# Semaphores of the query-bias preparation on the vector engine: names, counts and the sync-queue wait that uses them

A Trainium2 kernel in raw Bass, reviewed for correctness before it was run.

## The reference

~~~python
import numpy as np
import jax
import jax.numpy as jnp
def _softmax(x, axis=-1):
    return jax.nn.softmax(x, axis=axis)
def _gelu(x):
    return jax.nn.gelu(x, approximate=True)
def _silu(x):
    return jax.nn.silu(x)
def _sigmoid(x):
    return jax.nn.sigmoid(x)
def _layernorm(x, axis=-1, eps=1e-05):
    m = jnp.mean(x, axis=axis, keepdims=True)
    v = jnp.var(x, axis=axis, keepdims=True)
    return (x - m) / jnp.sqrt(v + eps)
def _scatter_add(tgt, idx, src, axis=0):
    return tgt.at[idx].add(src)
def _segment_sum(src, seg, n):
    return jax.ops.segment_sum(src, seg, n)
kernel_name = 'mk_xattn_seq_d2_seqx_r2_52002c'
def setup_inputs(seed: int=0):
    np.random.seed(seed)
    _w = jnp.asarray
    def _rec_inputs():
        import jax
        import jax.numpy as jnp
        _rk = jax.random.key(seed)
        x = -0.0005207 + 1.001 * jax.random.normal(jax.random.fold_in(_rk, 1), (2, 2048, 512), jnp.float32)
        _lenS = 2048 - jax.random.randint(jax.random.fold_in(_rk, 7), (2,), 0, max(1, 2048 // 4) + 1, jnp.int32)
        _lenS2 = 77 - jax.random.randint(jax.random.fold_in(_rk, 8), (2,), 0, max(1, 77 // 4) + 1, jnp.int32)
        _ctx_1024P = jax.random.normal(jax.random.fold_in(_rk, 11), (2, 16, 512), jnp.float32)
        _ctx_1024c = jax.random.dirichlet(jax.random.fold_in(_rk, 511), 0.3 * jnp.ones((16,), jnp.float32), (2, 77))
        _ctx_1024t = jnp.einsum('bsk,bkd->bsd', _ctx_1024c, _ctx_1024P)
        _ctx_1024t = _ctx_1024t * jax.lax.rsqrt(jnp.mean(jnp.square(_ctx_1024t)) + 1e-12) * 0.953939
        ctx_1024 = 4.13588e-05 + 0.999923 * (_ctx_1024t + 0.3 * jax.random.normal(jax.random.fold_in(_rk, 611), (2, 77, 512), jnp.float32))
        itok_S_0_4092 = jax.random.randint(jax.random.fold_in(_rk, 12), (2048,), 0, 4093, jnp.int32)
        return (x, ctx_1024, itok_S_0_4092)
    x, ctx_1024, itok_S_0_4092 = _rec_inputs()
    def _L0_xattn_setup():
        import jax, jax.numpy as jnp
        import numpy as np
        B, Q, K, D, H = (2, 512, 2048, 512, 16)
        DH = D // H
        LN_EPS = 1e-05
        def char_aware_mask(wb, cb, q_len, k_len):
            ws, we = (wb[:-1], wb[1:])
            nW = ws.shape[0]
            cs = cb[ws]
            ce = cb[we - 1]
            q = jnp.arange(q_len)
            i = jnp.clip(jnp.searchsorted(wb, q, side='right') - 1, 0, nW - 1)
            valid = (q >= ws[i]) & (q < we[i])
            j = jnp.arange(k_len)[None, :]
            in_char = (j >= cs[i][:, None]) & (j < ce[i][:, None])
            ps = ws[jnp.maximum(i - 1, 0)]
            in_prev = (i > 0)[:, None] & (j >= ps[:, None]) & (j < ws[i][:, None])
            ns = we[i]
            ne = wb[jnp.minimum(i + 2, nW)]
            in_next = (i < nW - 1)[:, None] & (j >= ns[:, None]) & (j < ne[:, None])
            return (valid[:, None] & (in_char | in_prev | in_next)).astype(jnp.float32)
        key = jax.random.key(seed)
        ks = jax.random.split(key, 10)
        queries = jax.random.normal(ks[0], (B, Q, D), jnp.float32)
        keys = jax.random.normal(ks[1], (B, K, D), jnp.float32)
        values = jax.random.normal(ks[2], (B, K, D), jnp.float32)
        word_boundaries = jnp.arange(0, Q + 1, 8, dtype=jnp.int32)
        char_boundaries = jnp.sort(jax.random.randint(ks[3], (Q,), 0, K + 1, dtype=jnp.int32))
        s = 0.02
        ln_gamma = jnp.ones((D,), jnp.float32)
        ln_beta = jnp.zeros((D,), jnp.float32)
        in_proj_w = jax.random.normal(ks[4], (3 * D, D), jnp.float32) * s
        in_proj_b = jnp.zeros((3 * D,), jnp.float32)
        out_w = jax.random.normal(ks[5], (D, D), jnp.float32) * s
        out_b = jnp.zeros((D,), jnp.float32)
        return dict(queries=queries, keys=keys, values=values, word_boundaries=word_boundaries, char_boundaries=char_boundaries, ln_gamma=ln_gamma, ln_beta=ln_beta, in_proj_w=in_proj_w, in_proj_b=in_proj_b, out_w=out_w, out_b=out_b)
    _L0_xattn_all = _L0_xattn_setup()
    _L0_xattn_in = {k: v for k, v in _L0_xattn_all.items() if k in ('word_boundaries', 'ln_gamma', 'ln_beta', 'in_proj_w', 'in_proj_b', 'out_w', 'out_b')}
    del _L0_xattn_all
    def _L1_xattn_setup():
        import jax, jax.numpy as jnp
        import numpy as np
        MODEL_DIM = 512
        NUM_HEADS = 8
        B, L = (16, 1024)
        key = jax.random.key(seed)
        ks = jax.random.split(key, 12)
        s = 1.0 / np.sqrt(MODEL_DIM)
        d = MODEL_DIM
        return {'query': jax.random.normal(ks[0], (B, L, d), jnp.float32), 'key_': jax.random.normal(ks[1], (B, L, d), jnp.float32), 'value': jax.random.normal(ks[2], (B, L, d), jnp.float32), 'Wq': jax.random.uniform(ks[3], (d, d), jnp.float32, -s, s), 'bq': jax.random.uniform(ks[4], (d,), jnp.float32, -s, s), 'Wk': jax.random.uniform(ks[5], (d, d), jnp.float32, -s, s), 'bk': jax.random.uniform(ks[6], (d,), jnp.float32, -s, s), 'Wv': jax.random.uniform(ks[7], (d, d), jnp.float32, -s, s), 'bv': jax.random.uniform(ks[8], (d,), jnp.float32, -s, s), 'Wo': jax.random.uniform(ks[9], (d, d), jnp.float32, -s, s), 'bo': jax.random.uniform(ks[10], (d,), jnp.float32, -s, s)}
    _L1_xattn_all = _L1_xattn_setup()
    _L1_xattn_in = {k: v for k, v in _L1_xattn_all.items() if k in ('Wq', 'bq', 'Wk', 'bk', 'Wv', 'bv', 'Wo', 'bo')}
    del _L1_xattn_all
    return {'x': x, 'ctx_1024': ctx_1024, 'itok_S_0_4092': itok_S_0_4092, 'L0_xattn_word_boundaries': _L0_xattn_in['word_boundaries'], 'L0_xattn_ln_gamma': _L0_xattn_in['ln_gamma'], 'L0_xattn_ln_beta': _L0_xattn_in['ln_beta'], 'L0_xattn_in_proj_w': _L0_xattn_in['in_proj_w'], 'L0_xattn_in_proj_b': _L0_xattn_in['in_proj_b'], 'L0_xattn_out_w': _L0_xattn_in['out_w'], 'L0_xattn_out_b': _L0_xattn_in['out_b'], 'L1_xattn_Wq': _L1_xattn_in['Wq'], 'L1_xattn_bq': _L1_xattn_in['bq'], 'L1_xattn_Wk': _L1_xattn_in['Wk'], 'L1_xattn_bk': _L1_xattn_in['bk'], 'L1_xattn_Wv': _L1_xattn_in['Wv'], 'L1_xattn_bv': _L1_xattn_in['bv'], 'L1_xattn_Wo': _L1_xattn_in['Wo'], 'L1_xattn_bo': _L1_xattn_in['bo']}
def reference(x, ctx_1024, itok_S_0_4092, L0_xattn_word_boundaries, L0_xattn_ln_gamma, L0_xattn_ln_beta, L0_xattn_in_proj_w, L0_xattn_in_proj_b, L0_xattn_out_w, L0_xattn_out_b, L1_xattn_Wq, L1_xattn_bq, L1_xattn_Wk, L1_xattn_bk, L1_xattn_Wv, L1_xattn_bv, L1_xattn_Wo, L1_xattn_bo):
    import jax
    import jax.numpy as jnp
    def _L0_xattn_ref(queries, keys, values, word_boundaries, char_boundaries, ln_gamma, ln_beta, in_proj_w, in_proj_b, out_w, out_b):
        import jax, jax.numpy as jnp
        import numpy as np
        B, Q, K, D, H = (2, 512, 2048, 512, 16)
        DH = D // H
        LN_EPS = 1e-05
        def char_aware_mask(wb, cb, q_len, k_len):
            ws, we = (wb[:-1], wb[1:])
            nW = ws.shape[0]
            cs = cb[ws]
            ce = cb[we - 1]
            q = jnp.arange(q_len)
            i = jnp.clip(jnp.searchsorted(wb, q, side='right') - 1, 0, nW - 1)
            valid = (q >= ws[i]) & (q < we[i])
            j = jnp.arange(k_len)[None, :]
            in_char = (j >= cs[i][:, None]) & (j < ce[i][:, None])
            ps = ws[jnp.maximum(i - 1, 0)]
            in_prev = (i > 0)[:, None] & (j >= ps[:, None]) & (j < ws[i][:, None])
            ns = we[i]
            ne = wb[jnp.minimum(i + 2, nW)]
            in_next = (i < nW - 1)[:, None] & (j >= ns[:, None]) & (j < ne[:, None])
            return (valid[:, None] & (in_char | in_prev | in_next)).astype(jnp.float32)
        b, q_len, d = queries.shape
        k_len = keys.shape[1]
        mask = char_aware_mask(word_boundaries, char_boundaries, q_len, k_len)
        mu = jnp.mean(queries, axis=-1, keepdims=True)
        var = jnp.var(queries, axis=-1, keepdims=True)
        x = (queries - mu) * jax.lax.rsqrt(var + LN_EPS) * ln_gamma + ln_beta
        wq, wk, wv = jnp.split(in_proj_w, 3, axis=0)
        bq, bk, bv = jnp.split(in_proj_b, 3)
        qh = (x @ wq.T + bq).reshape(b, q_len, H, DH)
        kh = (keys @ wk.T + bk).reshape(b, k_len, H, DH)
        vh = (values @ wv.T + bv).reshape(b, k_len, H, DH)
        scale = 1.0 / jnp.sqrt(jnp.asarray(DH, queries.dtype))
        scores = jnp.einsum('bqhd,bkhd->bhqk', qh * scale, kh) + mask[None, None]
        attn = jax.nn.softmax(scores, axis=-1)
        ctx = jnp.einsum('bhqk,bkhd->bqhd', attn, vh).reshape(b, q_len, d)
        out = ctx @ out_w.T + out_b
        return queries + out
    def _L1_xattn_ref(query, key_, value, Wq, bq, Wk, bk, Wv, bv, Wo, bo):
        import jax, jax.numpy as jnp
        import numpy as np
        MODEL_DIM = 512
        NUM_HEADS = 8
        B, L = (16, 1024)
        residual = query
        q = jnp.einsum('bld,de->ble', query, Wq) + bq
        k = jnp.einsum('bld,de->ble', key_, Wk) + bk
        v = jnp.einsum('bld,de->ble', value, Wv) + bv
        scale = (MODEL_DIM // NUM_HEADS) ** (-0.5)
        attn = jnp.einsum('bqd,bkd->bqk', q, k) * scale
        attn = jax.nn.softmax(attn, axis=-1)
        ctx = jnp.einsum('bqk,bkd->bqd', attn, v)
        out = jnp.einsum('bld,de->ble', ctx, Wo) + bo
        return residual + out
    x = _L0_xattn_ref(x, ctx_1024, ctx_1024, L0_xattn_word_boundaries, itok_S_0_4092, L0_xattn_ln_gamma, L0_xattn_ln_beta, L0_xattn_in_proj_w, L0_xattn_in_proj_b, L0_xattn_out_w, L0_xattn_out_b)
    x = _L1_xattn_ref(x, ctx_1024, ctx_1024, L1_xattn_Wq, L1_xattn_bq, L1_xattn_Wk, L1_xattn_bk, L1_xattn_Wv, L1_xattn_bv, L1_xattn_Wo, L1_xattn_bo)
    return x
_drawn_inputs = setup_inputs
def setup_inputs(seed=0):
    import zlib
    import numpy as np
    out = dict(_drawn_inputs(seed))
    spreads = {'L0_xattn_ln_gamma': (1.0, 0.6),
     'L0_xattn_ln_beta': (0.0, 0.8),
     'L0_xattn_in_proj_b': (0.0, 0.1),
     'L0_xattn_out_b': (0.0, 0.1)}
    factors = {'L1_xattn_bq': 8.0, 'L1_xattn_bk': 8.0, 'L1_xattn_bv': 4.008}
    for name, (base, spread) in spreads.items():
        noise = np.random.default_rng([zlib.crc32(name.encode()), seed]).standard_normal(out[name].shape)
        drawn = base * np.exp(spread * noise) if base else spread * noise
        out[name] = jnp.asarray(drawn.astype(out[name].dtype))
    for name, factor in factors.items():
        out[name] = (out[name] * factor).astype(out[name].dtype)
    return out
~~~

## The kernel before

This version passed the check below.

Parts that the change does not touch are left out, as marked.

~~~python
from contextlib import ExitStack
import concourse.bass as bass
from concourse import mybir
ALU = mybir.AluOpType
ACT = mybir.ActivationFunctionType
AX = mybir.AxisListType
F32 = mybir.dt.float32
F32R = mybir.dt.float32r
F16 = mybir.dt.float16
BF16 = mybir.dt.bfloat16
I32 = mybir.dt.int32
P = 128
EPS = 1e-5
def two_cross_attentions(
    nc: bass.Bass,
    x: bass.AP,
    ctx_in: bass.AP,
    char_bounds: bass.AP,
    word_bounds: bass.AP,
    gamma: bass.AP,
    beta: bass.AP,
    w_in: bass.AP,
# ... lines 23 to 34 left out
):
    B, S, D = x.shape
    J = ctx_in.shape[1]
    H = 16
    DH = D // H
    KT = D // P
    HPT = P // DH
    W = word_bounds.shape[0] - 1
    T = 512
    SUB = T // P
    QT = S // T
    NT = B * QT
    NCB = char_bounds.shape[0]
    CC = NCB // P
    SCALE0 = float(DH) ** -0.5
    SCALE1 = float(D // 8) ** -0.5
    GJ = HPT * J
    BJ = B * J
    NV = 9
    AHEAD = 2
    NPROB = HPT + AHEAD
# ... lines 56 to 58 left out
    with ExitStack() as ctx:
        def sem(name):
            return ctx.enter_context(nc.semaphore(name))
        def keep(name, shape, dt):
            return ctx.enter_context(nc.sbuf_tensor(name, shape, dt))
# ... lines 64 to 81 left out
        ident = keep("ident", [P, P], F32)
        q_bias = keep("q_bias", [P, KT], F32)
        bv_cols = keep("bv_cols", [P, KT], F32)
        tok = keep("tok", [W, T], F16)
        wlo = keep("wlo", [W, 1], F32)
        whi = keep("whi", [W, 1], F32)
        banks = ctx.enter_context(nc.psum_tensor("banks", [P, 8, 512], F32))
        bank = [banks[:, i, :] for i in range(8)]
        xs = [keep(f"x{i}", [P, SUB, D], F32) for i in range(2)]
        att = keep("att", [P, 2, T], F32)
        stats = keep("stats", [P, SUB, 6], F32)
        mean = [keep(f"mean{i}", [P, SUB], F32) for i in range(2)]
# ... lines 94 to 98 left out
        with ExitStack() as prep:
            def tmp(name, shape, dt):
                return prep.enter_context(nc.sbuf_tensor(name, shape, dt))
            ones = tmp("ones", [P, P], F32)
            vcols = tmp("vcols", [P, NV * KT], F32)
            w_in_sb = tmp("w_in_sb", [P, 3 * KT, D], F32)
            wo1_sb = w_in_sb[:, 0:KT, :]
            wk1_sb = w_in_sb[:, KT:2 * KT, :]
            w_out_sb = tmp("w_out_sb", [P, KT, D], F32)
            wq1_sb = tmp("wq1_sb", [P, KT, D], F32)
# ... lines 109 to 111 left out
            with ExitStack() as early:
                ctx_sb = early.enter_context(nc.sbuf_tensor("ctx_sb", [J, B, D], F32))
# ... lines 114 to 120 left out
            m_f = tmp("m_f", [P, KT, B, J], F32)
            v1T = tmp("v1T", [P, KT, BJ], F32)
            w2_f = tmp("w2_f", [P, KT, B, J], F32)
            vrows = tmp("vrows", [NV * KT, P], F32)
            gs = tmp("gs", [P, KT], F32)
            cb_i = tmp("cb_i", [CC, P], I32)
            cb_f = tmp("cb_f", [CC, P], F32)
            cb_c = tmp("cb_c", [P, CC], BF16)
            wb_i = tmp("wb_i", [P, W + 1], I32)
            wb32 = tmp("wb32", [P, W + 1], F32)
            widx = tmp("widx", [P, 2 * W], F32)
            widx2 = tmp("widx2", [P, 2 * W], F32)
            kcol = tmp("kcol", [P, CC], F32)
            wcol_i = tmp("wcol_i", [W, 4], I32)
            wcol = tmp("wcol", [W, 4], F32)
            ce_cs = tmp("ce_cs", [P, 1], F32)
            act_mark = tmp("act_mark", [P, 1], F32)
            beta_rows = tmp("beta_rows", [P, D], F32)
            p1ones = tmp("p1ones", [P, 2], F32)
            dve_mark = tmp("dve_mark", [P, 1], F32)
            cend = tmp("cend", [W, 1], F32)
            ge = tmp("ge", [W, 3, J], F32)
            rng = tmp("rng", [W, 3, J], F32)
            wT0 = tmp("wT0", [P, KT, D], F32)
            ctxT0 = tmp("ctxT0", [P, KT, BJ], F32)
            v0T = tmp("v0T", [P, KT, BJ], F32)
        with ExitStack() as last_only:
            rd_last = last_only.enter_context(nc.sbuf_tensor("rd_last", [P, 2, T], F32))
        zT_hi = keep("zT_hi", [P, KT, T], F32R)
        zT_lo = keep("zT_lo", [P, KT, T], F32R)
        q_hi = keep("q_hi", [P, KT, T], F32R)
        q_lo = keep("q_lo", [P, KT, T], F32R)
        qstack = keep("qstack", [P, H, T], F32R)
        onehot = keep("onehot", [P, T], F32R)
        with ExitStack() as heads_only:
            prob = heads_only.enter_context(nc.sbuf_tensor("prob", [J, NPROB, T], F32))
        assert NPROB == 6
        begun = keep("begun", [W, T], F32)
        rd = keep("rd", [P, T], F32)
        s1t = keep("s1t", [J, T], F32)
        p1T_hi = keep("p1T_hi", [J + 2, T], F32R)
        p1T_lo = keep("p1T_lo", [J + 2, T], F32R)
        mrows = keep("mrows", [2 * H, T], F32)
        s1z = keep("s1z", [J, 2, T], F32)
        attT_hi = keep("attT_hi", [P, KT, T], F32R)
        with ExitStack() as z_only:
            z = z_only.enter_context(nc.sbuf_tensor("z", [P, SUB, D], F32))
        attT_lo = keep("attT_lo", [P, KT, T], F32R)
        p1 = keep("p1", [P, SUB, J + 2], F32)
        sc1 = p1[:, :, 0:J]
        sc1b = keep("sc1b", [P, SUB, J], F32)
        mx = sc1b[:, :, 0:H]
        mx_hr = sc1b[:, :, H:2 * H].bitcast(F32R)
        mx2 = keep("mx2", [P, SUB, 2 * H], F32)
        nmax1 = keep("nmax1", [P, SUB], F32)
        sum1 = keep("sum1", [P, SUB], F32)
        rsum1 = keep("rsum1", [P, SUB], F32)
        e1 = sc1b
        s_vec = sem("s_vec")
        s_word = sem("s_word")
        s_ctx = sem("s_ctx")
        s_wq = sem("s_wq")
        s_wk = sem("s_wk")
        s_wv = sem("s_wv")
        s_w1 = [sem(f"s_w1_{i}") for i in range(5)]
        s_bias1 = sem("s_bias1")
        s_kstack = sem("s_kstack")
        const_ready = sem("const_ready")
        job_done = sem("job_done")
        act_took = sem("act_took")
        dve_took = sem("dve_took")
        pool_step = sem("pool_step")
        cb_ready = sem("cb_ready")
        gs_ready = sem("gs_ready")
        hi_done = sem("hi_done")
        wo_split = sem("wo_split")
        prep_lo = sem("prep_lo")
        qb_step = sem("qb_step")
        qb_step2 = sem("qb_step2")
        wq_split = sem("wq_split")
        k_split = sem("k_split")
        kdiag_done = sem("kdiag_done")
        v0T_done = sem("v0T_done")
        v0T_ready = sem("v0T_ready")
        v0_done = sem("v0_done")
        v0_ready = sem("v0_ready")
        prep_step = sem("prep_step")
        bq1_ready = sem("bq1_ready")
        pick_ready = sem("pick_ready")
        act_prepared = sem("act_prepared")
        dve_prepared = sem("dve_prepared")
        x_loaded = [[sem(f"x_loaded{i}_{sub}") for sub in range(SUB)] for i in range(2)]
        x_stored = [sem(f"x_stored{sub}") for sub in range(SUB)]
        stack_loaded = sem("stack_loaded")
        step = sem("step")
        veps_ready = sem("veps_ready")
        rstd_ready = sem("rstd_ready")
        z_ready = sem("z_ready")
        z_turned = sem("z_turned")
        zhi_ready = sem("zhi_ready")
        zlo_ready = sem("zlo_ready")
        q_done = sem("q_done")
        qhi_ready = sem("qhi_ready")
        qlo_ready = sem("qlo_ready")
        s1z_done = sem("s1z_done")
        s1z_ready = sem("s1z_ready")
        maxs_done = sem("maxs_done")
        max_taken = sem("max_taken")
        mx_ready = sem("mx_ready")
        mx_turned = sem("mx_turned")
        mrows_ready = sem("mrows_ready")
        mrows_spread = [sem(f"mrows_spread{i}") for i in range(2)]
        pads_ready = sem("pads_ready")
        rd_ready = sem("rd_ready")
        onehot_ready = sem("onehot_ready")
        scores_done = sem("scores_done")
        prob_ready = sem("prob_ready")
        group_used = sem("group_used")
        att_ready = sem("att_ready")
        atthi_ready = sem("atthi_ready")
        attlo_ready = sem("attlo_ready")
        s1a_done = sem("s1a_done")
        s1a_ready = sem("s1a_ready")
        s1_turned = sem("s1_turned")
        nmax1_ready = sem("nmax1_ready")
        e1_ready = sem("e1_ready")
        p1_ready = sem("p1_ready")
        p1_turned = sem("p1_turned")
        p1Thi_ready = sem("p1Thi_ready")
        p1Tlo_ready = sem("p1Tlo_ready")
        out_done = sem("out_done")
        out_ready = sem("out_ready")
        def at(t, per, c):
            return t * per + c
        JCTX = 0
        JWK = JCTX + 2
        JV = JWK + KT
        JK = JV + 1
        JWQ = JK + KT
        JWQ1 = JWQ + KT
        JK1 = JWQ1 + KT
        JM = JK1 + KT
        JV1 = JM + KT
        JP = JV1 + KT
        JWO = JP + 1
        JVWT = JWO + KT
        JVW = JVWT + KT
        JW2 = JVW + B
        JCOL = JW2 + KT
        JC = JCOL + 1
        JWV = JC + 1
        NJ = JWV + KT
        assert JV % 2 == 0
        ACT_JOBS = (NJ + 1) // 2
        NCONST = 8 + KT + 2 * B
        SCORE_BANKS = [(0, 1, 7)[h % 3] for h in range(H - HPT)] + [0, 1] * (HPT // 2)
        TURN_BANKS = (7, 7, 0, 1)
        MAX_BANKS = (2, 7, 0, 1)
        V_BQ, V_BK, V_GAMMA, V_BETA, V_BOUT, V_BQ1, V_BK1, V_BV1, V_BV = range(NV)
        def taken(eng, n):
            if n % 2 == 0:
                eng.wait_ge(act_took, n // 2 + 1)
            else:
                eng.wait_ge(dve_took, n // 2 + 1)
        def vcol(v, k):
            return vcols[:, v * KT + k:v * KT + k + 1]
        block = ctx.enter_context(nc.Block())
        @block.sync
        def _(sp):
            w_in_v = w_in.rearrange("(t p) d -> p t d", p=P)
            def rows(dst, src, signal):
                sp.dma_start(dst[:, :, :], src.rearrange("(t p) d -> p t d", p=P)).then_inc(signal, 16)
            sp.dma_start(ctx_sb[:, :, :], ctx_in.rearrange("b j d -> j b d")).then_inc(s_ctx, 16)
            sp.dma_start(w_in_sb[:, KT:2 * KT, :], w_in_v[:, KT:2 * KT, :]).then_inc(s_wk, 16)
            vecs = [b_in[0:D], b_in[D:2 * D], gamma, beta, b_out, bq1, bk1, bv1, b_in[2 * D:3 * D]]
            for n, v in enumerate(vecs):
                sp.dma_start(vrows[n * KT:(n + 1) * KT, :], v.rearrange("(k p) -> k p", p=P)).then_inc(s_vec, 16)
            sp.dma_start(cb_i[:, :], char_bounds.rearrange("(c p) -> c p", p=P)).then_inc(s_vec, 16)
            sp.dma_start(w_in_sb[:, 0:KT, :], w_in_v[:, 0:KT, :]).then_inc(s_wq, 16)
            sp.dma_start(beta_rows[:, :], beta.rearrange("(o d) -> o d", o=1).broadcast_to([P, D])).then_inc(s_wq, 16)
            rows(wq1_sb, wq1, s_w1[0])
            wb = word_bounds.rearrange("(w o) -> w o", o=1)
            with nc.allow_non_contiguous_dma(reason="65 word boundaries, one per partition"):
                for dst, src in (((0, W, 0), (0, W)), ((0, W, 1), (1, W + 1)),
                                 ((0, 1, 2), (0, 1)), ((1, W, 2), (0, W - 1)),
                                 ((0, W - 1, 3), (2, W + 1)), ((W - 1, W, 3), (W, W + 1))):
                    sp.dma_start(wcol_i[dst[0]:dst[1], dst[2]:dst[2] + 1], wb[src[0]:src[1], :]).then_inc(s_word, 16)
            sp.dma_start(wb_i[:, :], word_bounds.rearrange("(o w) -> o w", o=1).broadcast_to([P, W + 1])).then_inc(s_word, 16)
            sp.wait_ge(job_done, JWK + KT)
            rows(wk1_sb, wk1, s_w1[1])
            for sub in range(SUB):
                sp.dma_start(xs[0][:, sub, :], x_t[0, 0, :, sub]).then_inc(x_loaded[0][sub], 16)
            rows(wv1_sb, wv1, s_w1[2])
            rows(w_out_sb, w_out, s_w1[3])
            sp.wait_ge(job_done, JWQ + KT)
            sp.wait_ge(qb_step, KT)
            rows(wo1_sb, wo1, s_w1[4])
            sp.dma_start(w_in_sb[:, 2 * KT:3 * KT, :], w_in_v[:, 2 * KT:3 * KT, :]).then_inc(s_wv, 16)
            sp.wait_ge(k_split, 1)
            for slot, src in enumerate((kT_hi, kT_hi, kT_lo)):
                for a in range(HPT):
                    for b in range(B):
                        sp.dma_start(kstack[DH * slot:DH * (slot + 1), b, a::HPT, :].bitcast(F32),
                                     src[DH * a:DH * (a + 1), :, b, :].bitcast(F32)).then_inc(s_kstack, 16)
            sp.wait_ge(job_done, JM + KT)
            for b in range(B):
                sp.dma_start(vw1[J:J + 1, b, :], bo1.rearrange("(o d) -> o d", o=1)).then_inc(s_bias1, 16)
                sp.dma_start(vw1[J + 1:J + 2, b, :], b_out.rearrange("(o d) -> o d", o=1)).then_inc(s_bias1, 16)
            for sub in range(SUB):
                sp.dma_start(xs[1][:, sub, :], x_t[1, 0, :, sub]).then_inc(x_loaded[1][sub], 16)
            def load(t_prev, q, s):
                for sub in range(SUB):
                    sp.wait_ge(x_stored[sub], at(t_prev, 16, 16))
                    sp.dma_start(xs[s][:, sub, :], x_t[s, q, :, sub]).then_inc(x_loaded[s][sub], 16)
            def stack(t, halves=1):
                ks = KT // halves
                for k0 in range(0, KT, ks):
                    sp.wait_ge(qlo_ready, at(t, KT, k0 + ks))
                    sp.wait_ge(qhi_ready, at(t, KT, k0 + ks))
                    for slot, src in enumerate((q_hi, q_lo, q_hi)):
                        for a in range(HPT):
                            sp.dma_start(qstack[DH * slot:DH * (slot + 1), a + k0 * HPT:(k0 + ks) * HPT:HPT, :].bitcast(F32),
                                         src[DH * a:DH * (a + 1), k0:k0 + ks, :].bitcast(F32))\
                              .then_inc(stack_loaded, 16)
            def spread_max(t):
                sp.wait_ge(mrows_ready, at(t, 1, 1))
                for i in range(2):
                    sp.dma_start(qstack[96:P, i * H // 2:(i + 1) * H // 2, :].bitcast(F32),
                                 mrows[:, :].unsqueeze(1).broadcast_to([2 * H, H // 2, T])).then_inc(mrows_spread[i], 16)
            def store(t, q, s):
                for sub in range(SUB):
                    sp.wait_ge(out_ready, at(t, SUB, SUB + sub + 1))
                    sp.dma_start(out_t[s, q, :, sub], xs[s][:, sub, :]).then_inc(x_stored[sub], 16)
            stack(0, halves=2)
            spread_max(0)
            def tile(t, q, s, more=True, loads=True):
                if more:
                    stack(t + 1)
                    spread_max(t + 1)
                store(t, q, s)
                if loads:
                    load(t, q + 1, s)
            with sp.Fori(0, QT - 1) as i:
                for s in range(2):
                    tile(2 * i + s, i, s)
            for s in range(2):
                tile(NT - 2 + s, QT - 1, s, more=s == 0, loads=False)
            for sub in range(SUB):
                sp.wait_ge(x_stored[sub], 16 * NT)
        @block.gpsimd
        def _(pool):
            n = 0
            def link(ins):
                nonlocal n
                n += 1
                ins.then_inc(pool_step, 1)
                pool.wait_ge(pool_step, n)
            consts = 0
            def ready(ins):
                nonlocal consts
                consts += 1
                ins.then_inc(const_ready, 1)
                pool.wait_ge(const_ready, consts)
            link(pool.memset(ident[:, :], 0.0))
            ready(pool.affine_select(out=ident[:, :], in_=ident[:, :], compare_op=ALU.not_equal, fill=1.0, base=0,
                                     pattern=[[-1, P]], channel_multiplier=1))
            ready(pool.memset(ones[:, :], 1.0))
            ready(pool.memset(kdiag_lo[:, :, :, :].bitcast(F32), 0.0))
            ready(pool.memset(kdiag_hi[:, :, :, :].bitcast(F32), 0.0))
            ready(pool.iota(tok[:, :], pattern=[[1, T]], base=0, channel_multiplier=0,
                      allow_small_or_imprecise_dtypes=True))
            ready(pool.iota(kcol[:, :], pattern=[[P, CC]], base=0, channel_multiplier=1,
                      allow_small_or_imprecise_dtypes=True))
# ... lines 394 to 414 left out
            with pool.Fori(0, NT - 1) as t:
                root(t + 1)
                for g in range(KT - 1):
                    pool.wait_ge(atthi_ready, at(t, KT, g + 1))
                    pool.tensor_tensor(attT_lo[:, g, :], att[:, g % 2, :], attT_hi[:, g, :],
                                       ALU.subtract).then_inc(attlo_ready, 1)
        @block.tensor
        def _(pe):
# ... lines 423 to 449 left out
            for k in range(KT):
                turn_weight(JWK, w_in_sb, KT, k)
            pe.wait_ge(s_vec, 16 * (NV + 1))
            b = job(JV)
# ... lines 454 to 461 left out
            for k in range(KT):
                turn_weight(JWQ, w_in_sb, 0, k)
            pe.wait_ge(s_w1[0], 16)
            for k in range(KT):
# ... lines 466 to 513 left out
            for k in range(KT):
                turn_weight(JWV, w_in_sb, 2 * KT, k)
            def turn_z(t, sub, z_part=None):
                pe.wait_ge(z_ready, at(t, SUB, sub + 1))
# ... lines 518 to 649 left out
            taken(pe, NJ - 1 - (NJ - 1 - 7) % 8)
            turn_z(0, 0, att[:, 0])
            for n in range(NJ - 8, NJ):
                taken(pe, n)
            v0_transposed(0)
            turn_z(0, 1, att[:, 1])
            turn_z(0, 2, att[:, 0])
            turn_z(0, 3, att[:, 1])
            v0_transposed(1)
            pe.wait_ge(act_prepared, 1)
# ... lines 660 to 754 left out
        def _(act):
# ... lines 756 to 820 left out
            def q_high(t, s, before=None):
                for m in range(KT):
# ... lines 823 to 825 left out
                    act.activation(q_hi[:, m, :], bank[m % 3][:, :], ACT.Identity,
                                   bias=q_bias[:, m:m + 1]).then_inc(qhi_ready, 1)
                act.wait_ge(s1z_done, at(t, 1, 1))
                act.activation(s1z[:, s, :], bank[1][0:J, :], ACT.Copy).then_inc(s1z_ready, 1)
# ... lines 830 to 832 left out
            def att_high(t, g):
                act.wait_ge(att_ready, at(t, KT, g + 1))
                act.activation(attT_hi[:, g, :], att[:, g % 2, :], ACT.Copy).then_inc(atthi_ready, 1)
            act.wait_ge(s_kstack, 16 * 3 * HPT * B)
            act.wait_ge(dve_prepared, 1)
# ... lines 838 to 882 left out
        def _(dve):
# ... lines 884 to 889 left out
            def take(n):
                dve.wait_ge(job_done, n + 1)
                dst, src, bias, factor = takes(n)
                if bias is not None:
                    dve.tensor_scalar(dst, src, bias, None, ALU.add).then_inc(dve_took, 1)
                elif factor is not None:
                    dve.tensor_scalar(dst, src, factor, None, ALU.mult).then_inc(dve_took, 1)
                else:
                    dve.tensor_copy(dst, src).then_inc(dve_took, 1)
# ... lines 899 to 910 left out
            def normalise(t, q, s):
# ... lines 912 to 916 left out
                own(ins)
                even, odd = stats[:, :, 0:3], stats[:, :, 3:6]
                count(dve.tensor_tensor(mean[s][:, :], even[:, :, 1], odd[:, :, 1], ALU.add))
                count(dve.tensor_tensor(mdiff[:, :], even[:, :, 1], odd[:, :, 1], ALU.subtract))
                own(dve.tensor_tensor(veps[:, :], even[:, :, 2], odd[:, :, 2], ALU.add))
                count(dve.tensor_scalar(mean[s][:, :], mean[s][:, :], 0.5, None, ALU.mult))
                count(dve.tensor_tensor(mdiff[:, :], mdiff[:, :], mdiff[:, :], ALU.mult))
                own(dve.tensor_scalar(veps[:, :], veps[:, :], 1.0 / D, EPS, ALU.mult, ALU.add))
                dve.scalar_tensor_tensor(out=veps[:, :], in0=mdiff[:, :], scalar=0.25, in1=veps[:, :],
                                         op0=ALU.mult, op1=ALU.add).then_inc(veps_ready, 1)
                dve.wait_ge(rstd_ready, at(t, 1, 1))
                own(dve.reciprocal(std[s][:, :], rstd[:, :]))
            def z_part(t, s, sub, dst=None):
                dve.tensor_scalar(z[:, sub, :] if dst is None else dst, xs[s][:, sub, :], mean[s][:, sub:sub + 1], rstd[:, sub:sub + 1],
                                  ALU.subtract, ALU.mult).then_inc(z_ready, 1)
            def z_low(t, sub):
                dve.wait_ge(zhi_ready, at(t, SUB, sub + 1))
                part = slice(sub * P, (sub + 1) * P)
                dve.tensor_tensor(zT_lo[:, :, part], bank[TURN_BANKS[sub]][:, :].rearrange("p (k c) -> p k c", k=KT),
                                  zT_hi[:, :, part], ALU.subtract).then_inc(zlo_ready, 1)
            def q_low(t, m):
                dve.wait_ge(qhi_ready, at(t, KT, m + 1))
                dve.scalar_tensor_tensor(out=q_lo[:, m, :], in0=bank[m % 3][:, :], scalar=q_bias[:, m:m + 1],
                                         in1=q_hi[:, m, :], op0=ALU.add, op1=ALU.subtract).then_inc(qlo_ready, 1)
            def take_max(t, us=range(SUB * KT)):
                for u in us:
                    sub, g = u // KT, u % KT
                    dve.wait_ge(maxs_done, at(t, SUB * KT, u + 1))
                    dve.tensor_reduce(mx[:, sub, g * HPT:(g + 1) * HPT],
                                      bank[MAX_BANKS[u % KT]][:, 0:GJ].rearrange("p (a j) -> p a j", a=HPT), AX.X,
                                      ALU.max).then_inc(max_taken, 1)
            def split_max(t):
                dve.wait_ge(max_taken, at(t, SUB * KT, SUB * KT))
                own(dve.tensor_copy(mx_hr, mx))
                own(dve.tensor_copy(mx2[:, :, 0:H], mx_hr))
                dve.tensor_tensor(mx2[:, :, H:2 * H], mx, mx_hr, ALU.subtract).then_inc(mx_ready, 1)
            def one_hot():
                own(dve.tensor_scalar(begun[:, :], tok[:, :], wlo[:, :], None, ALU.is_ge))
                dve.scalar_tensor_tensor(out=onehot[0:W, :], in0=tok[:, :], scalar=whi[:, :], in1=begun[:, :],
                                         op0=ALU.is_lt, op1=ALU.mult).then_inc(onehot_ready, 1)
            def invert(t):
                dve.wait_ge(group_used, at(t, KT, KT))
                dve.reciprocal(rd[:, :], bank[2][:, :]).then_inc(rd_ready, 1)
            def divide_last(t, g):
                if g == KT - 1:
                    att_low(t, g - 1)
                dve.wait_ge(group_used, at(t, KT, g + 1))
                dve.reciprocal(rd_last[:, g % 2, :], bank[2][:, :]).then_inc(rd_ready, 1)
                dve.wait_ge(rd_ready, at(t, 1, g + 1))
                if g >= 2:
                    dve.wait_ge(attlo_ready, at(t, KT, g - 1))
                dve.tensor_tensor(att[:, g % 2, :], bank[3 + g][:, :], rd_last[:, g % 2, :], ALU.mult).then_inc(att_ready, 1)
                if g in (1, 2):
                    att_low(t, g - 1)
            def divide(t, g):
                own(dve.stream_shuffle(att[:, g % 2, :], rd[:, :], [g] * DH))
                dve.tensor_tensor(att[:, g % 2, :], bank[3 + g][:, :], att[:, g % 2, :], ALU.mult).then_inc(att_ready, 1)
            def att_low(t, g):
                dve.wait_ge(atthi_ready, at(t, KT, g + 1))
                dve.tensor_tensor(attT_lo[:, g, :], att[:, g % 2, :], attT_hi[:, g, :],
                                  ALU.subtract).then_inc(attlo_ready, 1)
            def take_all(j0, j1):
                for n in range(j0 + 1 - j0 % 2, j1, 2):
                    take(n)
            def pick_chunks(c0, c1):
                for c in range(c0, c1):
                    dve.tensor_scalar(pick[:, c, :], widx[:, :], kcol[:, c:c + 1], None, ALU.is_equal)\
                       .then_inc(pick_ready, 1)
            take_all(JCTX, JV)
            dve.wait_ge(s_vec, 16 * (NV + 1))
            dve.tensor_scalar(cb_f[:, :], cb_i[:, :], 0, J, ALU.max, ALU.min).then_inc(cb_ready, 1)
            taken(dve, JV)
            dve.tensor_copy(bv_cols[:, :], vcols[:, V_BV * KT:(V_BV + 1) * KT]).then_inc(prep_lo, 1)
            dve.tensor_scalar(gs[:, :], vcols[:, V_GAMMA * KT:(V_GAMMA + 1) * KT], SCALE0, None,
                              ALU.mult).then_inc(gs_ready, 1)
            dve.wait_ge(s_wq, 32)
            for m in range(KT):
                dve.tensor_tensor(att[:, m % 2, :], w_in_sb[:, m, :], beta_rows[:, :], ALU.mult).then_inc(qb_step, 1)
                if m % 2:
                    take(JK + m - JK % 2)
                    dve.wait_ge(qb_step, m + 1)
                    dve.tensor_reduce(q_bias[:, m - 1:m + 1], att[:, :, :], AX.X, ALU.add).then_inc(qb_step2, 1)
                    dve.wait_ge(qb_step2, m // 2 + 1)
            link(dve.tensor_tensor(q_bias[:, :], q_bias[:, :], vcols[:, V_BQ * KT:(V_BQ + 1) * KT], ALU.add))
            link(dve.tensor_scalar(q_bias[:, :], q_bias[:, :], SCALE0, None, ALU.mult))
            dve.wait_ge(hi_done, 1)
            dve.tensor_tensor(kT_lo[:, :, :, :], kT[:, :, :, :], kT_hi[:, :, :, :], ALU.subtract).then_inc(k_split, 1)
            take_all(JWQ, JWQ1)
            take_all(JWQ1, JM)
            dve.wait_ge(gs_ready, 1)
            for k in range(KT):
                dve.wait_ge(hi_done, 2 + k)
                dve.scalar_tensor_tensor(out=wqT_lo[:, k, :], in0=wT0[:, k, :], scalar=gs[:, k:k + 1],
                                         in1=wqT_hi[:, k, :], op0=ALU.mult, op1=ALU.subtract).then_inc(wq_split, 1)
            dve.wait_ge(const_ready, 6)
            dve.wait_ge(s_word, 16 * 7)
            link(dve.tensor_copy(wb32[:, :], wb_i[:, :]))
            dve.tensor_copy(widx[:, 0:W], wb32[:, 0:W])
            link(dve.tensor_scalar(widx[:, W:2 * W], wb32[:, 1:W + 1], 1.0, None, ALU.subtract))
            link(dve.tensor_scalar(widx2[:, :], widx[:, :], 0.0, float(NCB), ALU.is_lt, ALU.mult))
            link(dve.tensor_tensor(widx2[:, :], widx2[:, :], widx[:, :], ALU.add))
            link(dve.tensor_scalar(widx[:, :], widx2[:, :], 0.0, float(NCB - 1), ALU.max, ALU.min))
            pick_chunks(0, CC)
            dve.tensor_scalar(bq1_cols[:, :], vcols[:, V_BQ1 * KT:(V_BQ1 + 1) * KT], SCALE1, None, ALU.mult)\
               .then_inc(bq1_ready, 1)
            take_all(JM, JV1)
            dve.wait_ge(hi_done, KT + 2)
            dve.tensor_tensor(m_lo[:, :, :, :], m_f[:, :, :, :], m_hi[:, :, :, :], ALU.subtract).then_inc(prep_lo, 1)
            take_all(JV1, JWO)
            normalise(0, 0, 0)
            z_part(0, 0, 0, att[:, 0, :])
            z_part(0, 0, 1, att[:, 1, :])
            take_all(JWO, JVW)
            for k in range(KT):
                dve.wait_ge(hi_done, KT + 3 + k)
                dve.tensor_tensor(woT_lo[:, k, :], wT0[:, k, :], woT_hi[:, k, :], ALU.subtract).then_inc(wo_split, 1)
            dve.wait_ge(const_ready, 4)
            dve.wait_ge(k_split, 1)
            for b in range(B):
                for a in range(HPT):
                    rows = slice(DH * a, DH * (a + 1))
                    dve.tensor_copy(kdiag_lo[rows, b, :, a * J:(a + 1) * J], kT_lo[rows, :, b, :])\
                       .then_inc(kdiag_done, 1)
            take_all(JVW, JW2)
            link(dve.tensor_copy(wcol[:, :], wcol_i[:, :]))
            taken(dve, JP)
            link(dve.tensor_copy(cend[:, :], ce_cs[W:2 * W, :]))
            link(dve.tensor_copy(wlo[:, :], wcol[:, 0:1]))
            link(dve.tensor_copy(whi[:, :], wcol[:, 1:2]))
            bounds = ((ce_cs[0:W, :], cend[:, :]), (wcol[:, 2:3], wcol[:, 0:1]), (wcol[:, 1:2], wcol[:, 3:4]))
            for r, (lo, hi) in enumerate(bounds):
                link(dve.tensor_scalar(ge[:, r, :], tok[:, 0:J], lo, None, ALU.is_ge))
                link(dve.scalar_tensor_tensor(out=rng[:, r, :], in0=tok[:, 0:J], scalar=hi, in1=ge[:, r, :],
                                              op0=ALU.is_lt, op1=ALU.mult))
            link(dve.tensor_tensor(rng[:, 0, :], rng[:, 0, :], rng[:, 1, :], ALU.max))
            link(dve.tensor_tensor(rng[:, 0, :], rng[:, 0, :], rng[:, 2, :], ALU.max))
            dve.tensor_copy(maskw[0:W, :], rng[:, 0, :]).then_inc(prep_lo, 1)
            dve.wait_ge(hi_done, 2 * KT + 3)
            dve.tensor_tensor(vw1_lo[:, :, :], vw1, vw1_hi[:, :, :], ALU.subtract).then_inc(prep_lo, 1)
            take_all(JW2, JCOL)
            dve.wait_ge(hi_done, 2 * KT + 4)
            dve.tensor_tensor(w2_lo[:, :, :, :], w2_f[:, :, :, :], w2_hi[:, :, :, :], ALU.subtract).then_inc(prep_lo, 1)
            take_all(JCOL, NJ)
            dve.wait_ge(prep_lo, 5)
            dve.wait_ge(kdiag_done, 2 * B * HPT)
            dve.wait_ge(wo_split, KT)
            dve.wait_ge(dve_took, NJ - ACT_JOBS)
            dve.memset(p1ones[:, :], 1.0).then_inc(out_ready, SUB)
            dve.wait_ge(out_ready, SUB)
            dve.tensor_copy(dve_mark[:, :], p1ones[:, 0:1]).then_inc(dve_prepared, 1)
            dve.wait_ge(z_turned, 1)
            z_part(0, 0, 2, att[:, 0, :])
            z_low(0, 0)
            dve.wait_ge(z_turned, 2)
            z_part(0, 0, 3, att[:, 1, :])
            z_low(0, 1)
            z_low(0, 2)
            z_low(0, 3)
            for m in range(KT):
                q_low(0, m)
# ... lines 1077 to 1079 left out
            for m in range(1, KT, 2):
                dve.wait_ge(v0T_done, m + 1)
                dve.tensor_scalar(v0T[:, m, :], bank[3 + m][:, 0:BJ], bv_cols[:, m:m + 1], None, ALU.add)\
                   .then_inc(v0T_ready, 1)
            dve.wait_ge(v0_done, 2)
# ... lines 1085 to 1087 left out
            NSTEP = 2 * (SUB + 6 + 1 + 2 * SUB + 1 + SUB + 2 + KT) + 3
            def tile(t, q, s, more=True):
# ... lines 1090 to 1109 left out
                if more:
# ... lines 1111 to 1115 left out
                    if s == 1:
                        own(dve.tensor_scalar(wlo[:, :], wlo[:, :], float(T), None, ALU.subtract))
                        own(dve.tensor_scalar(whi[:, :], whi[:, :], float(T), None, ALU.subtract))
                        one_hot()
                own_all([dve.tensor_scalar(sc1b[:, sub, :], colm[:, s, :], mean[s][:, sub:sub + 1], None, ALU.mult)
                         for sub in range(SUB)])
                dve.wait_ge(s1_turned, at(t, 1, 1))
                own_all([dve.scalar_tensor_tensor(out=sc1b[:, sub, :], in0=bank[7][:, sub * J:(sub + 1) * J],
                                                  scalar=std[s][:, sub:sub + 1], in1=sc1b[:, sub, :],
                                                  op0=ALU.mult, op1=ALU.add) for sub in range(SUB)])
                own(dve.tensor_tensor(sc1, sc1b[:, :, :],
                                      bank[0][:, 0:SUB * J].rearrange("p (s j) -> p s j", s=SUB), ALU.add))
                dve.tensor_reduce(nmax1[:, :], sc1, AX.X, ALU.max, negate=True).then_inc(nmax1_ready, 1)
                dve.wait_ge(e1_ready, at(t, SUB, SUB))
                own(dve.reciprocal(rsum1[:, :], sum1[:, :]))
                for sub in range(SUB):
                    ins = dve.tensor_scalar(p1[:, sub, 0:J], e1[:, sub, :], rsum1[:, sub:sub + 1], None, ALU.mult)
                    if sub < SUB - 1:
                        count(ins)
# ... lines 1135 to 1139 left out
                for sub in range(SUB):
                    dve.wait_ge(out_done, at(t, SUB, sub + 1))
                    dve.tensor_tensor(xs[s][:, sub, :], bank[3 + sub][:, :], xs[s][:, sub, :],
                                      ALU.add).then_inc(out_ready, 1)
            with dve.Fori(0, QT - 1) as i:
                base[0] = i * NSTEP + first
# ... lines 1146 to 1153 left out
_INS = ["x", "ctx_1024", "itok_S_0_4092", "L0_xattn_word_boundaries", "L0_xattn_ln_gamma", "L0_xattn_ln_beta",
# ... lines 1155 to 1157 left out
def kernel(**inputs):
# ... lines 1159 to 1164 left out
    for name in _INS:
        a = _np.ascontiguousarray(inputs[name])
        arrays[f"in_{name}_dram"] = a
        args.append(nc.dram_tensor(f"in_{name}_dram", a.shape, _mybir.dt.from_np(a.dtype), kind="ExternalInput").ap())
    shape = tuple(inputs["x"].shape)
    args.append(nc.dram_tensor("out_0_dram", shape, _mybir.dt.float32, kind="ExternalOutput").ap())
# ... lines 1171 to 1174 left out
~~~

## The change

The preparation phase folds the layer-norm beta into the query bias. VectorE multiplies each 128-row slice of the query projection by beta, sums the products in pairs into `q_bias`, adds the projection bias and scales the result. The two semaphores of this stage now carry names that say what they count: `qb_product` for finished products and `qb_summed` for finished pair sums. The schedule, the counts and the waits are meant to stay the same.

~~~diff
--- before.py
+++ after.py
@@ -194,10 +194,10 @@
         gs_ready = sem("gs_ready")
         hi_done = sem("hi_done")
         wo_split = sem("wo_split")
         prep_lo = sem("prep_lo")
-        qb_step = sem("qb_step")
-        qb_step2 = sem("qb_step2")
+        qb_product = sem("qb_product")
+        qb_summed = sem("qb_summed")
         wq_split = sem("wq_split")
         k_split = sem("k_split")
         kdiag_done = sem("kdiag_done")
         v0T_done = sem("v0T_done")
@@ -312,9 +312,9 @@
                 sp.dma_start(xs[0][:, sub, :], x_t[0, 0, :, sub]).then_inc(x_loaded[0][sub], 16)
             rows(wv1_sb, wv1, s_w1[2])
             rows(w_out_sb, w_out, s_w1[3])
             sp.wait_ge(job_done, JWQ + KT)
-            sp.wait_ge(qb_step, KT)
+            sp.wait_ge(qb_product, KT)
             rows(wo1_sb, wo1, s_w1[4])
             sp.dma_start(w_in_sb[:, 2 * KT:3 * KT, :], w_in_v[:, 2 * KT:3 * KT, :]).then_inc(s_wv, 16)
             sp.wait_ge(k_split, 1)
             for slot, src in enumerate((kT_hi, kT_hi, kT_lo)):
@@ -990,14 +990,14 @@
             dve.tensor_scalar(gs[:, :], vcols[:, V_GAMMA * KT:(V_GAMMA + 1) * KT], SCALE0, None,
                               ALU.mult).then_inc(gs_ready, 1)
             dve.wait_ge(s_wq, 32)
             for m in range(KT):
-                dve.tensor_tensor(att[:, m % 2, :], w_in_sb[:, m, :], beta_rows[:, :], ALU.mult).then_inc(qb_step, 1)
+                dve.tensor_tensor(att[:, m % 2, :], w_in_sb[:, m, :], beta_rows[:, :], ALU.mult).then_inc(qb_product, 1)
                 if m % 2:
                     take(JK + m - JK % 2)
-                    dve.wait_ge(qb_step, m + 1)
-                    dve.tensor_reduce(q_bias[:, m - 1:m + 1], att[:, :, :], AX.X, ALU.add).then_inc(qb_step2, 1)
-                    dve.wait_ge(qb_step2, m // 2 + 1)
+                    dve.wait_ge(qb_product, m + 1)
+                    dve.tensor_reduce(q_bias[:, m - 1:m + 1], att[:, :, :], AX.X, ALU.add).then_inc(qb_summed, 1)
+                    dve.wait_ge(qb_summed, m // 2 + 1)
             link(dve.tensor_tensor(q_bias[:, :], q_bias[:, :], vcols[:, V_BQ * KT:(V_BQ + 1) * KT], ALU.add))
             link(dve.tensor_scalar(q_bias[:, :], q_bias[:, :], SCALE0, None, ALU.mult))
             dve.wait_ge(hi_done, 1)
             dve.tensor_tensor(kT_lo[:, :, :, :], kT[:, :, :, :], kT_hi[:, :, :, :], ALU.subtract).then_inc(k_split, 1)
~~~

## The check

The check is the build for the chip, then a run in the instruction-level simulator with its race detector on. The run must end, and the outputs must be finite and agree with the reference within bounds. The ways it can end:

A. it passes
B. a data race: two accesses to the same memory (SBUF, PSUM or DRAM) that nothing orders, a PSUM bank conflict among them
C. a semaphore race: a wait that different increments can meet, or an increment or clear that is not ordered with a wait and can change what the wait sees
D. deadlock or hang: instructions wait on each other for ever, whether the build finds the cycle, the simulator stops, or the run times out
E. NaN or inf turns up in an output or on the way
F. wrong values: finite, but they differ from the reference by more than the check allows
G. a read of memory that was never written or still holds another tile's data, or an access out of bounds
H. the build refuses the kernel: no space, an operand or instruction that the hardware rules do not allow, or a check of the builder such as low-precision accumulation
I. the chip stops the program with an error

## The review, before the run

The diff replaces `qb_step` with `qb_product` and `qb_step2` with `qb_summed`. The declarations stay in the same place and order. No instruction, operand, threshold or increment differs, so the questions are whether the mapping is consistent and whether the stage still holds.

**Mapping.** `qb_product` is incremented by the multiply. It is awaited by `dve.wait_ge(qb_product, m + 1)` and `sp.wait_ge(qb_product, KT)`. `qb_summed` is incremented by the `tensor_reduce` and awaited by `dve.wait_ge(qb_summed, m // 2 + 1)`. All old uses in the shown code are converted and the two are not swapped.

**Counts.** With D = 512, KT = 4.
- Products are counted 1, 2, 3, 4. DVE waits for 2 at m = 1 and 4 at m = 3. SP waits for 4.
- Sums are counted 1, 2. The waits are 1 at m = 1 and 2 at m = 3.
- Every threshold is reached. Both semaphores have a single incrementing engine, and the stage runs once, outside `Fori`, so nothing is cleared or rebased.

**`att` as scratch.** Products 0 and 1 fill `att[:, 0]` and `att[:, 1]`. The reduce reads both after its wait for 2. Products 2 and 3 overwrite them only after `qb_summed` reaches 1, which closes the write-after-read. The second reduce finishes before `qb_summed` reaches 2, so the later `z_part(0, 0, 0, att[:, 0, :])` is safe.

**`q_bias`.** Each reduce writes columns `m - 1:m + 1`. The last `qb_summed` wait comes before the first `link`, so the bias add sees all four columns. The scale follows another `link`. `q_low` follows on the same engine. ACT waits on `dve_prepared` before its main work, and that signal comes after these steps.

**`w_in_sb[:, 0:KT]` reuse.** `wo1_sb` aliases the query rows. SP overwrites them after `job_done` reaches JWQ + KT = 15 and `qb_product` reaches 4. The first covers the TensorE transposes and the second covers all four DVE reads, because each increment belongs to the multiply itself.

**Inputs.** `dve.wait_ge(s_wq, 32)` needs both DMAs on `s_wq`: the query rows and the broadcast beta, 16 each. `vcols` is ready through `taken(dve, JV)`.

**Deadlock.** `take(JK + m - JK % 2)` has JK = 7, so it takes jobs 7 and 9, both odd and so DVE's. Those takes do not depend on SP passing its new-named wait. SP waits on DVE products, which need only `s_wq`, `s_vec` and earlier jobs. SP issued those loads before the wait, so there is no cycle.

**DVE job total.** The takes are 3 + 2 + 2 + 4 + 2 + 3 + 4 + 1 + 2 + 3 = 26. That matches `NJ - ACT_JOBS` = 52 - 26.

**Resources and numerics.** The number of semaphores is the same. No buffer, dtype, bank or arithmetic changes, so numerics and memory use equal those of the passing version.

**Least trusted place.** The sections left out, chiefly the TensorE and ScalarE preparation code, could still hold a use of an old name, which would be a `NameError` while the kernel is built. This is unlikely. The consumers visible around those sections use other signals: ACT waits on `dve_prepared`, and TensorE paces itself on `act_took` and `dve_took`. The only engine outside DVE with a visible reason to watch the products is SP, and its wait was renamed. A clash with an existing `qb_product` or `qb_summed` is also unlikely, since the shown semaphore list is contiguous and has neither.

Chances: A 95%, B 1%, C 0.5%, D 0.5%, E 0.3%, F 0.5%, G 0.2%, H 1.7%, I 0.3%.

Forecast: A

## The result

The version passed the check.

## Why

The change renames two semaphores and alters nothing else. In the diff every removed line has an added line that differs only in `qb_step` → `qb_product` or `qb_step2` → `qb_summed`. The version before passed the same check. The rename is sound if each increment and its waits moved to the same new name, and they did.

**`qb_product`.** The multiply increments it once per slice, so with KT = 512 / 128 = 4 it counts 1 to 4. Its waits are `dve.wait_ge(qb_product, m + 1)`, which is 2 at m = 1 and 4 at m = 3, and `sp.wait_ge(qb_product, KT)`, which is 4. All are reachable.

**`qb_summed`.** The `tensor_reduce` increments it at m = 1 and m = 3, so it ends at 2. The wait `dve.wait_ge(qb_summed, m // 2 + 1)` asks for 1 and then 2.

**Reuse of `att`.** The slot `att[:, m % 2, :]` holds products 0 and 1, then 2 and 3. The wait on `qb_product` orders each pair before the reduce that reads it. The wait on `qb_summed` orders that reduce before the next pair overwrites the slots. One engine does all of it, yet the wait before the reduce has a reason: the Trainium skill's "VectorE: DVE Perf Modes" says that the pipeline flush does not make a same-engine read of fresh data safe. That passage measures reads of fresh data, not the overwrite after a read that the first wait on `qb_summed` orders.

**Reuse of `w_in_sb[:, 0:KT, :]`.** `wo1_sb` names the same bytes as the query weight. SP loads it after `sp.wait_ge(job_done, JWQ + KT)`, which is 15 and covers the transposes of that weight, and after `qb_product` reaches 4, which covers the four VectorE reads.

**No cycle.** In SP's order, the key rows, the vectors, the query rows and `beta_rows` are all issued before the `qb_product` wait. The four products need `s_wq` at 32 and earlier signals. None of the printed code makes them wait for a load that SP issues later.

Small slips that would have broken it (none was run):
- SP waiting on `qb_summed` for KT: the count ends at 2, so SP would stop before loading `wo1_sb` and the value rows.
- VectorE waiting on `qb_product` for `m // 2 + 1` after the reduce: already met, so no wait would order product 2's overwrite of `att[:, 0]` after the reduce's reads.
- Dropping SP's wait: no printed line makes `job_done` at 15 imply the four products, so the load could race with VectorE's reads.
- One old name left behind: Python would raise a `NameError` while the kernel is built.

The pass also answers for the lines left out: code run during the build holds no stale use of an old name. It does not settle whether each wait is the weakest that would do, since no run with a wait removed is shown.

## On a chip

The pass compares one simulated run with the reference and shows no run on a chip, so timing and real hardware ordering remain open. The rename gives the chip the same instructions, increments and thresholds, so by the code it adds no new risk. The wait between the products and the reduce that reads them is the kind the skill's VectorE page describes for a read after a write on that engine.

## The review in hindsight

The review forecast A and was right. The deciding step was to write out both semaphores as numbers: products counted to 4 against waits of 2, 4 and SP's 4, and sums counted to 2 against waits of 1 and 2. With the remark that the two names "are not swapped", that rules out the likeliest damage from such an edit.

Its check of `w_in_sb` reuse was the other useful step, because SP's wait is the only use of these semaphores outside VectorE and stands far from the increments. The job total of 26 is correct too, though the change could not affect it.

It named the left-out sections as the least trusted place, where an old name could survive. That was the right remaining doubt, and the pass closes it. One small gap is that the `q_bias` argument leans on VectorE's `link` waiting for its instruction. The printed body of `link` belongs to GpSimd, and VectorE's is among the lines left out. Those lines are unchanged from a version that passed, so the conclusion stands.

## What to carry to other kernels

When semaphores are renamed, list each new name with its increments, its final count and every wait on every engine, and check that each threshold can be reached and that each wait still names the right event. Two semaphores of one stage with different totals, here 4 and 2, are worth checking for a swap: one direction can hang a waiter and the other can let it through early. A wait on another engine that guards reuse of a buffer deserves the same look as those beside the increments.
